# A change to a kernel

A Trainium2 kernel in Tile for eight cores. Each change is traced through the code before it is run; then its result is given, and at the end why.

## The inputs

From the reference program:

~~~python
kernel_name = 'mk_perceiver_d1_seqx_r8_755cec'
~~~

The reference program's inputs, by name, type and shape, before any split over the cores:

~~~text
x: bfloat16 [16, 64, 512]
ctx_4096: bfloat16 [16, 128, 512]
L0_xattn_Wq: bfloat16 [512, 4096]
L0_xattn_Wk: bfloat16 [512, 512]
L0_xattn_Wv: bfloat16 [512, 512]
L0_xattn_Wo: bfloat16 [4096, 512]
L0_attn_wq: bfloat16 [512, 512]
L0_attn_wk: bfloat16 [512, 512]
L0_attn_wv: bfloat16 [512, 512]
L0_attn_wo: bfloat16 [512, 512]
L0_ffn_router_weight: bfloat16 [64, 512]
L0_ffn_router_bias: bfloat16 [64]
L0_ffn_expert_bias: bfloat16 [64, 512]
~~~

## The kernel

This version passes the check below.

~~~python
import numpy as np
import ml_dtypes
import concourse.bass as bass
from concourse import mybir
from concourse.libnrt import (
    TRN2_NUM_CORES_PER_NODE as NODE,
    PhysicalAddress,
    get_dma_mask_from_physical,
    logical_to_physical_core_id,
)
BF = mybir.dt.bfloat16
F32 = mybir.dt.float32
ALU = mybir.AluOpType
ACTF = mybir.ActivationFunctionType
AX = mybir.AxisListType
NEG = -1.0e30
PIECES = (slice(0, 256), slice(256, 512))
RECV = [((1, 2), 0, 256), ((4, 5), 0, 256), ((3, 6), 0, 256), ((4, 5), 256, 512), ((1, 2), 256, 512),
        ((3, 6), 256, 512), ((7,), 0, 512)]
def input_shard_spec():
    return {
        "x": (("core_a", "core_b", "hbm"), None, None),
        "ctx_4096": (("core_a", "core_b", "hbm"), None, None),
    }
def _tables():
    inv = 1.0 / 10000.0 ** (np.arange(0, 16, 2).astype(np.float32) / 16)
    p = np.arange(128)
    t = np.arange(128) % 64
    f = inv[(p % 16) // 2][:, None] * t[None, :].astype(np.float32)
    cos = np.cos(f)
    sin = np.sin(f) * np.where(p % 2 == 0, -1.0, 1.0)[:, None]
    perm = np.zeros((128, 128), np.float32)
    perm[p, p ^ 1] = 1.0
    opar = np.concatenate([np.tile((p // 16) % 2 == t, (128, 1)) for t in range(2)], 1).astype(np.float32)
    ident = np.eye(128, dtype=np.float32)
    q = np.arange(128) % 64
    k = np.arange(64)
    cmask = np.where(k[None, :] <= q[:, None], 0.0, NEG)
    return np.concatenate([ident, perm, cos, sin, opar, cmask], 1).astype(ml_dtypes.bfloat16)
def _plan(logical, node_id_4):
    phys = [logical_to_physical_core_id(logical - logical % 8 + r, node_id_4 & 1, trn_type="TRN2") for r in range(8)]
    masks = [get_dma_mask_from_physical(p, phys[0]) for p in phys]
    return logical % 8, PhysicalAddress.from_phys(phys[0]), masks
def kernel(tc, ins, outs):
    nc = tc.nc
    cb_d = nc.inline_tensor(_tables(), name="cbt")
    V, S, T, G = nc.vector, nc.scalar, nc.tensor, nc.gpsimd
    S.preload_act_table_set("natural_log_exp_and_others")
    with (
        tc.sbuf_pool(name="w", bufs=1) as wp,
        tc.sbuf_pool(name="wk", bufs=2) as kp,
        tc.sbuf_pool(name="st", bufs=4) as sp,
        tc.psum_pool(name="psy", bufs=1) as py,
    ):
        x = wp.tile([128, 512], BF, name="x")
        ctx = wp.tile([128, 2, 512], BF, name="ctx")
        idt = wp.tile([128, 128], BF, name="idt")
        cb = wp.tile([128, 704], BF, name="cb")
        wk = wp.tile([128, 4, 512], BF, name="wk")
        wv = wp.tile([128, 4, 512], BF, name="wv")
        wq = [[wp.tile([128, 4, 512], BF, name=f"wq{g}_{i}") for i in range(2)] for g in range(4)]
        wo = [[wp.tile([128, 4, 512], BF, name=f"wo{g}_{i}") for i in range(2)] for g in range(4)]
        wqr = ins["L0_xattn_Wq"].rearrange("(c p) n -> p c n", p=128)
        wor = ins["L0_xattn_Wo"].rearrange("(c p) n -> p c n", p=128)
        r4 = lambda n: ins[n].rearrange("(c p) n -> p c n", p=128)
        ld = nc.sync.dma_start
        ld(out=idt[:], in_=cb_d[:, 0:128])
        ld(out=ctx[:, 0, :], in_=ins["ctx_4096"][0])
        ld(out=x[:], in_=ins["x"].rearrange("b s d -> (b s) d"))
        ld(out=ctx[:, 1, :], in_=ins["ctx_4096"][1])
        for h in range(2):
            ld(out=wk[:, 2 * h:2 * h + 2, :], in_=r4("L0_xattn_Wk")[:, 2 * h:2 * h + 2, :])
        def ld_wq(g, i):
            o = g * 1024 + i * 512
            ld(out=wq[g][i][:], in_=wqr[:, :, o:o + 512])
        def ld_wo(g, i):
            o = g * 8 + i * 4
            k = 2 if g == 2 else 4
            for h in range(0, 4, k):
                ld(out=wo[g][i][:, h:h + k, :], in_=wor[:, o + h:o + h + k, :])
        rw = wp.tile([64, 512], BF, name="rw")
        ld(out=rw[:], in_=ins["L0_ffn_router_weight"][:, :])
        ld_wq(0, 0)
        ld_wq(0, 1)
        ld(out=wv[:], in_=r4("L0_xattn_Wv"))
        ld_wq(1, 0)
        ld_wq(1, 1)
        aw = {}
        aw["wo"] = wp.tile([128, 4, 512], BF, name="awo")
        for c in range(4):
            ld(out=aw["wo"][c * 32:(c + 1) * 32, :, :],
               in_=ins["L0_attn_wo"][c * 128:(c + 1) * 128, :].rearrange("(r q) n -> q r n", q=32))
        ld_wq(2, 0)
        ld_wq(2, 1)
        woT = wp.tile([128, 16, 128], BF, name="woT")
        nc.sync.dma_start_transpose(woT[:], aw["wo"][:].rearrange("p r n -> p (r n)"))
        ld_wo(0, 0)
        ld_wq(3, 0)
        ld_wo(0, 1)
        ld_wq(3, 1)
        for n in ("wk", "wq", "wv"):
            aw[n] = wp.tile([128, 4, 512], BF, name="a" + n)
        def ld_aw(n):
            for h in range(2):
                ld(out=aw[n][:, 2 * h:2 * h + 2, :], in_=r4("L0_attn_" + n)[:, 2 * h:2 * h + 2, :])
        ld_wo(1, 0)
        ld_wo(1, 1)
        ld_aw("wk")
        ld_wo(2, 0)
        ld_wo(2, 1)
        ld_wo(3, 0)
        ld(out=cb[:], in_=cb_d[:, 128:832])
        ld_wo(3, 1)
        ld_aw("wq")
        rbB = wp.tile([128, 64], BF, name="rbB")
        eb = wp.tile([64, 512], BF, name="eb")
        ld_aw("wv")
        ld(out=eb[:], in_=ins["L0_ffn_expert_bias"][:, :])
        ld(out=rbB[:], in_=ins["L0_ffn_router_bias"][:].unsqueeze(0).to_broadcast([128, 64]))
        ident = idt[:]
        perm = cb[:, 0:128]
        cosT = cb[:, 128:256]
        sinT = cb[:, 256:384]
        opar = cb[:, 384:640]
        cmask = cb[:, 640:704]
        epsc = wp.tile([128, 1], F32, name="epsc")
        V.memset(epsc[:], 1e-5)
        onem = wp.tile([128, 128], BF, name="onem")
        V.memset(onem[:], -1.0 / 512)
        BUFS = {"a": 2, "s": 2, "pt": 1, "ot": 1, "m": 2, "t": 2, "z": 3}
        cur = [None]
        def bank(tag, shape, dt=F32, bufs=None):
            bufs = BUFS[tag]
            return cur[0].tile(shape, dt, tag=tag, name=tag, bufs=bufs)
        def ln_stats(src):
            st = sp.tile([128, 6], F32, name="bst")
            mv = sp.tile([128, 2], F32, name="mv")
            V.bn_stats(out=st[:], in_=src)
            V.bn_aggr(out=mv[:], in_=st[:])
            rstd = sp.tile([128, 1], F32, name="rstd")
            S.activation(rstd[:], mv[:, 1:2], ACTF.Ln, bias=epsc[:])
            S.activation(rstd[:], rstd[:], ACTF.Exp, scale=-0.5)
            return mv, rstd
        def ln_apply(out, src, mv, rstd):
            V.tensor_scalar(out, src, mv[:, 0:1], rstd[:], op0=ALU.subtract, op1=ALU.mult)
        def transpose4(dst_fn, src, tag="a"):
            pt = bank(tag, [128, 4, 128], BF)
            for c in range(4):
                T.transpose(pt[:, c, :], src[:, c * 128:(c + 1) * 128], ident)
            dst_fn(pt)
        vz = [[wp.tile([128, 512], BF, name=f"vz{b}_{i}") for i in range(2)] for b in range(2)]
        for b in range(2):
            G.memset(vz[b][0][64:128, :], 0.0)
            G.memset(vz[b][1][0:64, :], 0.0)
        hsT = wp.tile([128, 4, 384], BF, name="hsT")
        xn = wp.tile([128, 512], BF, name="xn")
        vs = wp.tile([128, 2, 512], BF, name="vs")
        kt = wp.tile([128, 4, 384], BF, name="kt")
        ys = [py.tile([128, 4, 128], F32, name=f"y{i}") for i in range(2)]
        yj = lambda j: ys[j // 2][:, j % 2, :]
        sc = 1.0 / np.sqrt(128.0)
        qts, otss, pbs, ptsd = {}, {}, {}, {}
        def A(g, i):
            if i == 0:
                qts[g] = kp.tile([128, 2, 8, 64], BF, name="qt")
            ps = bank("a", [128, 4, 2, 64], bufs=1)
            for h in range(4):
                for c in range(4):
                    T.matmul(ps[:, h, :, :], wq[g][i][:, c, h * 128:(h + 1) * 128],
                             hsT[:, c, 128:256], start=(c == 0), stop=(c == 3))
            S.activation(qts[g][:, :, i * 4:(i + 1) * 4, :], ps[:].rearrange("p h b s -> p b h s"), ACTF.Copy, scale=sc)
        def B(u, halves=(0, 1)):
            g, b = divmod(u, 2)
            c0 = 0 if b == 0 else 256
            l0 = 128 + b * 64
            pbs.setdefault(u, [])
            for half in halves:
                ss = bank("s", [128, 2, 192])
                for j in range(2):
                    hp = half * 2 + j
                    q = qts[g][:, b, 2 * hp:2 * hp + 2, :]
                    if j == b:
                        T.matmul(ss[:, j, :], q, kt[:, g, b * 192:(b + 1) * 192], start=(j == 0), stop=True, skip_group_check=True)
                    else:
                        co, lo = (0, 128) if j == 0 else (64, 0)
                        T.matmul(ss[:, j, co:co + 128], q, kt[:, g, c0:c0 + 128], start=(j == 0), stop=True, skip_group_check=True)
                        T.matmul(ss[:, j, lo:lo + 64], q, kt[:, g, l0:l0 + 64], start=False, stop=True, skip_group_check=True)
                nm = sp.tile([128, 2], F32, name="nm")
                V.tensor_reduce(nm[:], ss[:], axis=AX.X, op=ALU.max, negate=True)
                sm = sp.tile([128, 2], F32, name="sm")
                pb = kp.tile([128, 2, 192], BF, name="pb", bufs=6)
                pbs[u].append(pb)
                for j in range(2):
                    S.activation(pb[:, j, :], ss[:, j, :], ACTF.Exp, bias=nm[:, j:j + 1], scale=1.0,
                                 accum_out=sm[:, j:j + 1])
                rs = sp.tile([128, 2], F32, name="rs")
                V.reciprocal(rs[:], sm[:])
                for j in range(2):
                    V.tensor_scalar(pb[:, j, :], pb[:, j, :], rs[:, j:j + 1], None, op0=ALU.mult)
        def C(u):
            pt = bank("pt", [128, 6, 128], BF)
            for half in range(2):
                p = pbs[u][half][:].rearrange("p j k -> p (j k)")
                for blk, lo in ((2 * half, 0), (4 + half, 128), (2 * half + 1, 256)):
                    T.transpose(pt[:, blk, :], p[:, lo:lo + 128], ident)
            ptsd[u] = kp.tile([128, 6, 128], BF, name="pts")
            V.tensor_copy(ptsd[u][:], pt[:])
        def D(u):
            g, b = divmod(u, 2)
            if b == 0:
                otss[g] = kp.tile([128, 8, 2, 64], BF, name="ots")
            ot = bank("ot", [128, 2, 2, 128])
            T.matmul(ot[:].rearrange("p a j q -> p (a j q)"), vs[:, b, g * 128:(g + 1) * 128],
                     ptsd[u][:, 0:4, :].rearrange("p k q -> p (k q)"), start=True, stop=False, skip_group_check=True)
            for j in range(2):
                T.matmul(ot[:, :, j, :], vz[b][j][:, g * 128:(g + 1) * 128], ptsd[u][:, 4:6, :], start=False, stop=True,
                         skip_group_check=True)
            S.copy(otss[g][:, :, b, :], ot[:].rearrange("p a j (h s) -> p (a j h) s", h=2))
        def E0():
            for j in range(4):
                T.matmul(yj(j), x[:, j * 128:(j + 1) * 128], ident, start=(j % 2 == 0), stop=False, skip_group_check=True)
        def E(g, i, js=range(4), bs=slice(0, 2)):
            n = (bs.stop - bs.start) * 64
            for j in js:
                for h in range(4):
                    T.matmul(yj(j)[:, bs.start * 64:bs.stop * 64], wo[g][i][:, h, j * 128:(j + 1) * 128],
                             otss[g][:, i * 4 + h, bs, :], start=False,
                             stop=(g == 3 and i == 1 and h == 3), skip_group_check=True)
        every = [wp.tile([128, len(g), hi - lo], BF, name=f"every{i}") for i, (g, lo, hi) in enumerate(RECV)]
        for t in every:
            G.memset(t[:], 0.0)
        vbd = wp.tile([128, 2, 16, 32], BF, name="vbd")
        G.memset(vbd[:], 0.0)
        onesbd = wp.tile([128, 32], BF, name="onesbd")
        G.memset(onesbd[:], 0.0)
        G.memset(onesbd[0:64, 0:16], 1.0)
        G.memset(onesbd[64:128, 16:32], 1.0)
        h0 = wp.tile([128, 512], F32, name="h0")
        h1 = wp.tile([128, 512], F32, name="h1")
        wsum = wp.tile([128, 512], BF, name="wsum")
        G.tensor_tensor(h0[:], aw["wk"][:, 0, :], aw["wk"][:, 1, :], op=ALU.add)
        G.tensor_tensor(h1[:], aw["wk"][:, 2, :], aw["wk"][:, 3, :], op=ALU.add)
        G.tensor_tensor(wsum[:], h0[:], h1[:], op=ALU.add)
        rwc = wp.tile([64, 512], BF, name="rwc")
        rwT = wp.tile([128, 4, 64], BF, name="rwT")
        gw = wp.tile([128, 4, 64], BF, name="gw")
        def RT():
            pr = bank("a", [128, 4, 64], BF)
            for c in range(4):
                T.transpose(pr[:, c, :], rwc[:, c * 128:(c + 1) * 128], ident[0:64, 0:64])
            S.copy(rwT[:], pr[:])
        def GW():
            pg = bank("a", [128, 4, 64])
            for r in range(4):
                for j in range(4):
                    T.matmul(pg[:, r, :], woT[:, 4 * r + j, :], rwT[:, j, :],
                             start=(j == 0), stop=(j == 3))
            S.copy(gw[:], pg[:])
        ss = {}
        def M(r):
            ss[r] = bank(("a", "a", "ot", "pt")[r], [128, 8, 64])
            T.matmul(ss[r][:], ident, cmask.unsqueeze(1).to_broadcast([128, 8, 64]), start=True, stop=False, skip_group_check=True)
        with tc.psum_pool(name="psa", bufs=1) as pa, tc.manual_schedule(engines={mybir.EngineType.PE}):
            cur[0] = pa
            junk = bank("pt", [128, 128])
            def warm(n):
                for _ in range(n):
                    T.matmul(junk[:], onem[:], onem[:], start=True, stop=True)
            warm(22)
            transpose4(lambda pt: S.copy(hsT[:, :, 0:128], pt[:]), ctx[:, 0, :], "s")
            warm(4)
            transpose4(lambda pt: V.tensor_copy(hsT[:, :, 256:384], pt[:]), ctx[:, 1, :], "s")
            warm(4)
            mv, rstd = ln_stats(x[:])
            ln_apply(xn[:], x[:], mv, rstd)
            rst = sp.tile([64, 6], F32, name="rst")
            rmv = sp.tile([64, 2], F32, name="rmv")
            V.bn_stats(out=rst[:], in_=rw[:])
            V.bn_aggr(out=rmv[:], in_=rst[:])
            V.tensor_scalar(rwc[:], rw[:], rmv[:, 0:1], None, op0=ALU.subtract)
            def VV(t):
                ps = bank(("ot", "ot", "pt")[t], [128, 512])
                lo = (0, 256, 128)[t]
                for c in range(4):
                    T.matmul(ps[:], hsT[:, c, lo:lo + 128], wv[:, c, :], start=(c == 0), stop=(c == 3))
                if t < 2:
                    V.tensor_copy(vs[:, t, :], ps[:])
                else:
                    vl = wp.tile([128, 512], BF, name="vl")
                    S.copy(vl[:], ps[:])
                    for b, eng in ((0, V), (1, G)):
                        for j in range(2):
                            eng.tensor_copy(vz[b][j][j * 64:(j + 1) * 64, :], vl[b * 64:(b + 1) * 64, :])
            kps = [bank(t, [128, 384]) for t in ("s", "s", "a", "a")]
            for cs in ((0, 1), (2, 3)):
                if cs[0]:
                    transpose4(lambda pt: V.tensor_copy(hsT[:, :, 128:256], pt[:]), xn[:], "ot")
                for lo in (0, 256):
                    for g in range(4):
                        for c in cs:
                            T.matmul(kps[g][:, lo:lo + 128], wk[:, c, g * 128:(g + 1) * 128], hsT[:, c, lo:lo + 128],
                                     start=(c == 0 and lo == 0), stop=(c == 3), skip_group_check=True)
            for n, g in enumerate((2, 0, 3, 1)):
                for c in range(4):
                    T.matmul(kps[g][:, 128:256], wk[:, c, g * 128:(g + 1) * 128], hsT[:, c, 128:256], start=False, stop=(c == 3),
                             skip_group_check=True)
                if n % 2 == 0:
                    S.copy(kt[:, g, :], kps[g][:])
                else:
                    V.tensor_copy(kt[:, g, :], kps[g][:])
            A(0, 0)
            A(0, 1)
            B(0, (0,))
            VV(0)
            B(0, (1,))
            VV(2)
            E0()
            A(1, 0)
            B(1)
            VV(1)
            C(0)
            A(1, 1)
            D(0)
            for u in range(2, 8):
                g, b = divmod(u, 2)
                B(u)
                if u == 3:
                    RT()
                if u == 7:
                    GW()
                C(u - 1)
                if g < 3:
                    A(g + 1, b)
                if u >= 3:
                    E((u - 3) // 2, (u - 3) % 2)
                D(u - 1)
            E(2, 1)
            C(7)
            b0, b1 = slice(0, 1), slice(1, 2)
            E(3, 0, bs=b0)
            M(0)
            D(7)
            E(3, 1, bs=b0)
            M(1)
            for js in ((0, 1), (2, 3)):
                E(3, 0, js, b1)
                E(3, 1, js, b1)
            xT = wp.tile([128, 4, 128], BF, name="xT")
            for h in range(2):
                S.copy(xT[:, 2 * h:2 * h + 2, :], ys[h][:, 0:2, :])
            kq = {n: bank("s", [128, 4, 128]) for n in ("wk", "wq")}
            def KQ(n, cs, js):
                src = xT if n == "wk" else xcT
                for c in cs:
                    for j in js:
                        T.matmul(kq[n][:, c, :], aw[n][:, j, c * 128:(c + 1) * 128], src[:, j, :],
                                 start=(j == 0 and c == 0), stop=(n == "wq" and j == 3), skip_group_check=True)
            def KQm():
                for c in range(4):
                    T.matmul(kq["wk"][:, c, :], wsum[:, c * 128:(c + 1) * 128], nmB[:], start=False, stop=True, skip_group_check=True)
            KQ("wk", range(4), (0, 1))
            mb = bank("pt", [128, 128])
            for j in range(4):
                T.matmul(mb[:], onem[:], xT[:, j, :], start=(j == 0), stop=(j == 3))
            nmB = wp.tile([128, 128], BF, name="nmB")
            S.copy(nmB[:], mb[:])
            xcT = wp.tile([128, 4, 128], BF, name="xcT")
            V.tensor_tensor(xcT[:], xT[:], nmB[:].unsqueeze(1).to_broadcast([128, 4, 128]), op=ALU.add)
            x2 = ys[0][:].rearrange("p j t -> p (j t)")
            x2t = ys[1]
            for j in range(4):
                T.matmul(x2[:, j * 128:(j + 1) * 128], xT[:, j, :], ident, start=(j == 0), stop=False, skip_group_check=True)
            st1 = sp.tile([128, 6], F32, name="bst")
            mv = sp.tile([128, 2], F32, name="mv")
            V.bn_stats(out=st1[:], in_=x2)
            V.bn_aggr(out=mv[:], in_=st1[:])
            rstd = sp.tile([128, 1], F32, name="rstd")
            rs4 = sp.tile([128, 1], F32, name="rs4")
            drs = wp.tile([128, 128], BF, name="drs")
            KQ("wk", range(4), (2, 3))
            KQm()
            raw = {n: wp.tile([128, 4, 128], BF, name="raw" + n) for n in ("wk", "wq")}
            rot = {n: wp.tile([128, 4, 128], BF, name="rot" + n) for n in ("wk", "wq")}
            ke = wp.tile([128, 4, 2, 128], BF, name="ke")
            rsP = wp.tile([128, 2, 128], BF, name="rsP")
            b2 = lambda a: a.unsqueeze(1).to_broadcast([128, 2, 128])
            def evac_raw(n, h, eng):
                dst, src = raw[n][:, 2 * h:2 * h + 2, :], kq[n][:, 2 * h:2 * h + 2, :]
                eng.copy(dst, src) if eng is S else eng.tensor_copy(dst, src)
            pps, t1s = {}, {}
            def perm_mm(n, h, bk):
                pps[n, h] = bk if bk is x2t else bank(bk, [128, 2, 128])
                T.matmul(pps[n, h][:, 0:2, :].rearrange("p a t -> p (a t)"), perm,
                         raw[n][:, 2 * h:2 * h + 2].rearrange("p a t -> p (a t)"), start=True, stop=True)
            def cos_term(n, h, eng):
                t1s[n, h] = kp.tile([128, 2, 128], BF, name="t1", bufs=4)
                eng.tensor_tensor(t1s[n, h][:], raw[n][:, 2 * h:2 * h + 2], b2(cosT), op=ALU.mult)
            def rotate(n, h, viaact):
                t2 = kp.tile([128, 2, 128], BF, name="t2", bufs=4)
                src = pps[n, h][:, 0:2, :]
                if viaact:
                    sw = kp.tile([128, 2, 128], BF, name="sw", bufs=4)
                    S.copy(sw[:], src)
                    src = sw[:]
                V.tensor_tensor(t2[:], src, b2(sinT), op=ALU.mult)
                return t2
            def rot_sum(n, h, t2):
                V.tensor_tensor(rot[n][:, 2 * h:2 * h + 2], t1s[n, h][:], t2[:], op=ALU.add)
            def keys(h):
                sl = slice(2 * h, 2 * h + 2)
                V.tensor_tensor(ke[:, sl], rot["wk"][:, sl].unsqueeze(2).to_broadcast([128, 2, 2, 128]),
                                rsP[:].unsqueeze(1).to_broadcast([128, 2, 2, 128]), op=ALU.mult)
            evac_raw("wk", 0, S)
            evac_raw("wk", 1, V)
            S.activation(rstd[:], mv[:, 1:2], ACTF.Ln, bias=epsc[:])
            S.activation(rstd[:], rstd[:], ACTF.Exp, scale=-0.5)
            S.activation(drs[:], ident, ACTF.Copy, scale=rstd[:])
            KQ("wq", (0, 1), range(4))
            cos_term("wk", 0, G)
            cos_term("wk", 1, G)
            perm_mm("wk", 0, x2t)
            KQ("wq", (2,), range(4))
            perm_mm("wk", 1, "ot")
            rot_sum("wk", 0, rotate("wk", 0, False))
            rot_sum("wk", 1, rotate("wk", 1, True))
            KQ("wq", (3,), range(4))
            rp = bank("pt", [128, 2, 128])
            for t in range(2):
                T.matmul(rp[:, t, :], opar[:, t * 128:(t + 1) * 128], drs[:], start=True, stop=True)
            S.copy(rsP[:], rp[:])
            evac_raw("wq", 0, S)
            evac_raw("wq", 1, S)
            keys(0)
            keys(1)
            cos_term("wq", 0, G)
            pv_ = bank("s", [128, 512])
            def VJ(j):
                T.matmul(pv_[:], xcT[:, j, :], aw["wv"][:, j, :], start=(j == 0), stop=(j == 3))
            VJ(0)
            VJ(1)
            perm_mm("wq", 0, x2t)
            VJ(2)
            perm_mm("wq", 1, "pt")
            cos_term("wq", 1, G)
            rot_sum("wq", 0, rotate("wq", 0, True))
            rot_sum("wq", 1, rotate("wq", 1, True))
            G.tensor_scalar(rs4[:], rstd[:], 0.25, None, op0=ALU.mult)
            VJ(3)
            M(2)
            M(3)
            pv = pv_[:].rearrange("p (j t d) -> p j t d", t=2, d=16)
            for b in range(2):
                for t in range(2):
                    S.activation(vbd[t * 64:(t + 1) * 64, b, :, t * 16:(t + 1) * 16], pv[b * 64:(b + 1) * 64, :, t, :],
                                 ACTF.Copy, scale=rstd[b * 64:(b + 1) * 64, :])
            ps_, pos_ = {}, {}
            onT = wp.tile([128, 4, 128], BF, name="onT")
            lg = x2t[:].rearrange("p j t -> p (j t)")[:, 0:64]
            def SC(c):
                for b in range(2):
                    for r in range(4):
                        T.matmul(ss[r][b * 64:(b + 1) * 64, 2 * c:2 * c + 2, :], rot["wq"][32 * r:32 * r + 32, c, b * 64:(b + 1) * 64],
                                 ke[32 * r:32 * r + 32, c, :, b * 64:(b + 1) * 64], start=False, stop=False, skip_group_check=True)
            def NR(r):
                ps_[r] = sp.tile([128, 8], BF, name="nm8")
                V.tensor_reduce(ps_[r][:], ss[r][:], axis=AX.X, op=ALU.max, negate=True)
            def NX(r):
                T.matmul(ss[r][:], ident, ps_[r][:].unsqueeze(2).to_broadcast([128, 8, 64]), start=False, stop=True, skip_group_check=True)
                p = kp.tile([128, 4, 128], BF, name="p", bufs=4)
                S.activation(p[:].rearrange("p c k -> p (c k)"), ss[r][:].rearrange("p h k -> p (h k)"), ACTF.Exp, scale=rs4[:])
                ps_[r] = p
            def TP(r):
                pt = bank("s", [128, 4, 128], BF)
                for c in range(4):
                    T.transpose(pt[:, c, :], ps_[r][:, c, :], ident)
                pT = kp.tile([128, 4, 128], BF, name="pT", bufs=4)
                V.tensor_copy(pT[:], pt[:])
                ps_[r] = pT
            def PV(r):
                po = bank(("a", "a", "ot", "pt")[r], [128, 2, 128])
                for c in range(4):
                    T.matmul(po[c * 32:(c + 1) * 32, 1, :], onesbd[:], ps_[r][:, c, :], start=True, stop=True)
                    for b in range(2):
                        T.matmul(po[c * 32:(c + 1) * 32, 0, b * 64:(b + 1) * 64], vbd[:, b, c * 4 + r, :],
                                 ps_[r][:, c, b * 64:(b + 1) * 64], start=True, stop=True)
                rs = kp.tile([128, 128], F32, name="rs8", bufs=4)
                S.activation(rs[:], po[:, 1, :], ACTF.Ln)
                pos_[r] = (po, rs)
            def IV(r):
                S.activation(pos_[r][1][:], pos_[r][1][:], ACTF.Exp, scale=-1.0)
            def RC(r):
                po, rs = pos_[r]
                V.tensor_tensor(onT[:, r, :], po[:, 0, :], rs[:], op=ALU.mult)
            def W(r):
                T.matmul(x2, onT[:, r, :], aw["wo"][:, r, :], start=False, stop=(r == 3), skip_group_check=True)
                T.matmul(lg, onT[:, r, :], gw[:, r, :], start=False, stop=(r == 3), skip_group_check=True)
            with tc.manual_schedule(engines={mybir.EngineType.DVE, mybir.EngineType.Activation}):
                for c in range(4):
                    SC(c)
                for j in range(4):
                    T.matmul(lg, xT[:, j, :], rwT[:, j, :], start=(j == 0), stop=False, skip_group_check=True)
                junk = bank("s", [128, 512])
                def busy(n):
                    for _ in range(n):
                        T.matmul(junk[:], ident, xT[:].rearrange("p j t -> p (j t)"), start=True, stop=True)
                busy(2)
                for r in range(3):
                    NR(r)
                    NX(r)
                    if r < 2:
                        busy(1)
                NR(3)
                TP(0)
                NX(3)
                TP(1)
                TP(2)
                PV(0)
                IV(0)
                TP(3)
                RC(0)
                PV(1)
                PV(2)
                IV(1)
                RC(1)
                PV(3)
                IV(2)
                RC(2)
                W(0)
                W(1)
                IV(3)
                RC(3)
                W(2)
                W(3)
                junk = bank("s", [128, 512])
                busy(9)
                mv, rstd = ln_stats(x2)
                x2s = wp.tile([128, 512], F32, name="x2s")
                S.copy(x2s[:], x2)
                lgn = wp.tile([128, 64], F32, name="lgn")
                V.scalar_tensor_tensor(lgn[:], lg, rstd[:], rbB[:], op0=ALU.mult, op1=ALU.add)
                nm = sp.tile([128, 1], F32, name="nmr")
                V.tensor_reduce(nm[:], lgn[:], axis=AX.X, op=ALU.max, negate=True)
                e = wp.tile([128, 64], F32, name="e")
                se = sp.tile([128, 1], F32, name="se")
                S.activation(e[:], lgn[:], ACTF.Exp, bias=nm[:], accum_out=se[:])
                m8 = sp.tile([128, 8], F32, name="m8")
                V.max(out=m8[:], in_=lgn[:])
                rep = wp.tile([128, 64], F32, name="rep")
                V.match_replace(out=rep[:], in_to_replace=m8[:], in_values=lgn[:], imm_value=-3.0e38)
                nmr = sp.tile([128, 1], F32, name="nmrs")
                V.scalar_tensor_tensor(nmr[:], mv[:, 0:1], -1.0, rstd[:], op0=ALU.mult, op1=ALU.mult)
                rse = sp.tile([128, 1], F32, name="rse")
                V.reciprocal(rse[:], se[:])
                wd = wp.tile([128, 64], BF, name="wd")
                ws = sp.tile([128, 1], F32, name="ws")
                V.scalar_tensor_tensor(wd[:], rep[:], -3.0e38, e[:], op0=ALU.is_equal, op1=ALU.mult, accum_out=ws[:])
                pw = bank("ot", [64, 128], BF)
                T.transpose(pw[:], wd[:], ident)
                r2 = sp.tile([128, 1], F32, name="r2")
                V.tensor_tensor(r2[:], rse[:], rstd[:], op=ALU.mult)
                rn = sp.tile([128, 1], F32, name="rn")
                V.tensor_tensor(rn[:], rse[:], nmr[:], op=ALU.mult)
                a1 = sp.tile([128, 1], F32, name="a1")
                V.tensor_scalar(a1[:], ws[:], r2[:], 1.0, op0=ALU.mult, op1=ALU.add)
                bb = sp.tile([128, 1], F32, name="bb")
                V.tensor_tensor(bb[:], ws[:], rn[:], op=ALU.mult)
                wdT = wp.tile([64, 128], BF, name="wdT")
                V.tensor_copy(wdT[:], pw[:])
                t = wp.tile([128, 512], F32, name="t")
                fin = wp.tile([128, 512], BF, name="fin")
                pms = []
                for cs in PIECES:
                    pm = bank("a", [128, cs.stop - cs.start])
                    T.matmul(pm[:], wdT[:], eb[:, cs], start=True, stop=True)
                    pms.append(pm)
                V.tensor_scalar(t[:, PIECES[0]], x2s[:, PIECES[0]], a1[:], bb[:], op0=ALU.mult, op1=ALU.add)
                S.activation(t[:, PIECES[1]], x2s[:, PIECES[1]], ACTF.Identity, scale=a1[:], bias=bb[:])
                for cs, pm in zip(PIECES, pms):
                    V.scalar_tensor_tensor(fin[:, cs], pm[:], rse[:], t[:, cs], op0=ALU.mult, op1=ALU.add)
        orow = lambda g, lo, hi: outs[0].rearrange("(r b) s d -> (b s) r d", b=2)[:, g[0]:g[-1] + 1:max(1, g[-1] - g[0]), lo:hi]
        nc.sync.dma_start(out=orow((0,), 0, 512), in_=fin[:].unsqueeze(1))
        inside = lambda cs, lo, hi: lo <= cs.start and cs.stop <= hi
        group = [list(range(8))]
        with tc.collective(replica_groups=group, shared_outs=[t[:] for t in every], sems=len(RECV)) as cc:
            for arm in tc.SwitchCoreId([mybir.EngineType.Pool], n=4 * NODE):
                rank, dst, masks = _plan(arm.logical, arm.node_id_4)
                if rank == 0:
                    cc.wait_entry_barrier(synchronizes=[t[:] for t in every])
                    for i, (g, lo, hi) in enumerate(RECV):
                        n = sum(inside(cs, lo, hi) for cs in PIECES)
                        cc.wait_inc(cc.sems[i], n * sum(masks[r].bit_count() for r in g), acquire=[every[i][:]])
                else:
                    for cs in PIECES:
                        i = next(i for i, (g, lo, hi) in enumerate(RECV) if rank in g and inside(cs, lo, hi))
                        g, lo, _ = RECV[i]
                        cc.remote_dma(every[i][:, g.index(rank), cs.start - lo:cs.stop - lo], fin[:, cs], remote_sem=cc.sems[i],
                                      pid=dst.pnc, routing_id=dst.rid, dma_engine_mask=masks[rank])
        for (g, lo, hi), t in zip(RECV, every):
            nc.sync.dma_start(out=orow(g, lo, hi), in_=t[:])
~~~

## The check

Each version is built for the chip and then run in the instruction-level simulator with its race detector on. The run must end, and the outputs must be finite and agree with the reference within bounds. A version can fail by a data race, a semaphore race, a deadlock, NaN or inf, wrong values, a read of memory that it has not written, or a refusal by the build. The simulator fills memory that was never written with NaN and refuses most reads of bytes that still belong to an earlier tile. Tile gives a tile its slot at its first write; tiles of one tag take their slots in the order in which the code first writes them, while other ready work may be reordered; a deadlock over slots is found when the kernel is built.

## Change 1, to the kernel above

~~~diff
--- before.py
+++ after.py
@@ -132,12 +132,15 @@
         def bank(tag, shape, dt=F32, bufs=None):
             bufs = BUFS[tag]
             return cur[0].tile(shape, dt, tag=tag, name=tag, bufs=bufs)
-        def ln_stats(src):
+        def ln_stats(src, pool=False):
             st = sp.tile([128, 6], F32, name="bst")
             mv = sp.tile([128, 2], F32, name="mv")
             V.bn_stats(out=st[:], in_=src)
             V.bn_aggr(out=mv[:], in_=st[:])
             rstd = sp.tile([128, 1], F32, name="rstd")
+            if pool:
+                G.tensor_scalar(rstd[:], mv[:, 1:2], 1e-5, -0.5, op0=ALU.add, op1=ALU.pow)
+                return mv, rstd
             S.activation(rstd[:], mv[:, 1:2], ACTF.Ln, bias=epsc[:])
             S.activation(rstd[:], rstd[:], ACTF.Exp, scale=-0.5)
             return mv, rstd
@@ -533,7 +536,7 @@
                 W(3)
                 junk = bank("s", [128, 512])
                 busy(9)
-                mv, rstd = ln_stats(x2)
+                mv, rstd = ln_stats(x2, True)
                 x2s = wp.tile([128, 512], F32, name="x2s")
                 S.copy(x2s[:], x2)
                 lgn = wp.tile([128, 64], F32, name="lgn")
~~~

### Trace

1. The diff, hunk by hunk.
 - Hunk 1 gives `ln_stats` a parameter `pool=False`. With `pool` true, the two ScalarE instructions (Ln, Exp) are skipped and one GpSimd `tensor_scalar` writes `rstd` [128,1] F32 from `mv[:, 1:2]`, with immediates 1e-5 (add) and -0.5 (pow). Pool `sp`, names `bst`, `mv`, `rstd`, 4 bufs each.
 - Hunk 2 makes the late call `ln_stats(x2, True)`. `x2` is the PSUM view of `ys[0]`.

2. Memory legality of the GpSimd operands. `mv = sp.tile([128, 2], F32, name="mv")` and `rstd` come from `tc.sbuf_pool(name="st", bufs=4)`, so both are SBUF. The Trainium skill's PSUM page bars GpSimd from PSUM; in `ln_stats` only `V.bn_stats(out=st[:], in_=src)` reads `x2`, and that is VectorE. Input start is byte 4 of an 8-byte tile, a multiple of 4, so it is aligned. Both operands start at partition 0. Closed.

3. Is the op pair legal on GpSimd? The passing code already uses `G.tensor_scalar(rs4[:], rstd[:], 0.25, None, op0=ALU.mult)`, a single multiply with an immediate. The new form adds a second op, `ALU.pow`. The Trainium skill does not say which ALU ops GpSimd's `tensor_scalar` takes; it describes the elementwise path as computing in fp32 in software on the cores. No printed line refuses `pow`. This remains an open doubt of support, not a finding.

4. The value. Old: Ln(var + 1e-5), where `bias=epsc[:]` holds 1e-5, then Exp with scale -0.5, giving (var+1e-5)^-0.5. New: (var + 1e-5) raised to -0.5. For op0 then op1 the order is (in op0 s0) op1 s1, the order `ln_apply` relies on with subtract then mult. With var = 1, both give 0.999995. Base is positive: a variance is nonnegative and eps is added, so no NaN from a negative base. Closed as equal.

5. Who writes `mv` before the read? `V.bn_aggr(out=mv[:], in_=st[:])` writes both columns; the GpSimd read follows in program order. Tile tracks the read after write across engines and emits the wait. The DVE/GpSimd shared port is a lock that costs time, not data. Closed.

6. Does the manual schedule matter? The block is `tc.manual_schedule(engines={mybir.EngineType.DVE, mybir.EngineType.Activation})` inside one for PE. Pool is in neither, so the new instruction is scheduled by Tile. Could a Pool instruction ahead of it in its queue wait on something later? Earlier Pool work: memsets, `cos_term` on G, `G.tensor_scalar(rs4...)`, the `vz` copies for b=1. Their inputs are all produced before attention. Later Pool work includes the SwitchCoreId arm, which needs `fin` for ranks 1 to 7 and incoming data for rank 0.

7. Can Pool's collective block be placed ahead of the new op, closing a cycle? For a sender, `cc.remote_dma(..., fin[:, cs], ...)` reads `fin`, which depends on `rstd` through `lgn`, `r2` and `a1`; the new op is therefore a dependency ancestor of it. On rank 0 the block is the same traced construct, holding all arms, so the same dependency orders it after. `cc.wait_entry_barrier` sits in the arm too. No cycle found.

8. Slots of `rstd`, 4 bufs. First writes: first `ln_stats`, then the K/Q `rstd`, then the late one: three tiles under that name, in four slots. `mv` likewise has three, `bst` three. The new `rstd` tile has its first write on Pool instead of ScalarE; no reuse is needed, so no release is waited for. Closed.

9. DVE and ScalarE order after the removal. `V.bn_aggr`, then `S.copy(x2s[:], x2)` on ScalarE, no longer behind Ln and Exp. `x2` is read by both `bn_stats` (DVE) and `S.copy` (ACT) in one bank. The old code had Ln waiting on `bn_aggr`, which kept the two reads apart. Now `S.copy` may be ready while `bn_stats` reads. Is that a collision? Tile's bank tracker serializes any same-bank pair of two engines within a tensor, and both reads are of `ys[0]`, so the copy waits for `bn_stats`. Closed by that tracker.

10. Consumers of the new `rstd`: `V.scalar_tensor_tensor(lgn[:], lg, rstd[:], rbB[:], ...)`, `nmr`, `r2`. All are DVE reads of a Pool write, so a cross-engine wait is emitted; `lg` is PSUM bank `ys[1]`, finished by `W(3)`. The removed ScalarE pair took only reads of `epsc`, still used by the others; the Exp of `e` keeps the same table set. Closed.

11. Weighing. Values agree, slots fit, and dependencies are tracked. The riskiest new access is `S.copy(x2s[:], x2)` no longer behind `bn_aggr`, closed by the per-bank serialization. The remaining doubt is whether the builder takes `pow` on GpSimd. The forecast is a pass, with a build refusal as the alternative.

Verdict before the run: it passes the check (chance of passing: 83 in 100).

### Result

The version was refused by the build.

~~~text
AssertionError: tensor_scalar on nc.gpsimd: op0=add and op1=pow must each be one of bypass, add, subtract, mult, max, min, is_equal, is_gt, is_ge, is_le, is_lt, the Pool engine's TENSOR_SCALAR op set (neuron-cc: NCC_IXCG966 "Instruction engine check failed (Pool)"; a bit-vector op pair is a Vector-engine-only form there, NCC_IBIR766). not_equal and the bit-vector ops run on nc.vector.tensor_scalar; divide, pow, mod and abs_max on neither engine's tensor_scalar
~~~

## Trying a fix

The message refuses `tensor_scalar` on `nc.gpsimd` with `op0=add` and `op1=pow`. That is change 1's `G.tensor_scalar(rstd[:], mv[:, 1:2], 1e-5, -0.5, op0=ALU.add, op1=ALU.pow)`. `add` is in the Pool set and `pow` is not; neither engine's `tensor_scalar` takes it, so moving the line to `V` would not help. Step 3 left this as a doubt. The other Pool `tensor_scalar`, for `rs4`, uses only `mult`. This repair forms (var + 1e-5)^-0.5 on Pool from admitted ops. Newton's step f(1.5 - 0.5 r f²) needs only `mult` and `add`. The earlier `rstd`, taken of `x2` before attention, is a seed; r is the new variance plus 1e-5 times its square. A `max` at 0.4 keeps the first factor positive.

~~~diff
--- before.py
+++ after.py
@@ -133,5 +133,5 @@
             bufs = BUFS[tag]
             return cur[0].tile(shape, dt, tag=tag, name=tag, bufs=bufs)
-        def ln_stats(src, pool=False):
+        def ln_stats(src, seed=None):
             st = sp.tile([128, 6], F32, name="bst")
             mv = sp.tile([128, 2], F32, name="mv")
@@ -139,6 +139,19 @@
             V.bn_aggr(out=mv[:], in_=st[:])
             rstd = sp.tile([128, 1], F32, name="rstd")
-            if pool:
-                G.tensor_scalar(rstd[:], mv[:, 1:2], 1e-5, -0.5, op0=ALU.add, op1=ALU.pow)
+            if seed is not None:
+                ratio = sp.tile([128, 1], F32, name="nratio")
+                fac = sp.tile([128, 1], F32, name="nfac")
+                stp = sp.tile([128, 1], F32, name="nstp")
+                G.tensor_scalar(ratio[:], mv[:, 1:2], 1e-5, None, op0=ALU.add)
+                G.tensor_tensor(ratio[:], ratio[:], seed[:], op=ALU.mult)
+                G.tensor_tensor(ratio[:], ratio[:], seed[:], op=ALU.mult)
+                G.tensor_scalar(fac[:], ratio[:], -0.5, 1.5, op0=ALU.mult, op1=ALU.add)
+                G.tensor_scalar(fac[:], fac[:], 0.4, None, op0=ALU.max)
+                for _ in range(4):
+                    G.tensor_tensor(stp[:], fac[:], fac[:], op=ALU.mult)
+                    G.tensor_tensor(stp[:], stp[:], ratio[:], op=ALU.mult)
+                    G.tensor_scalar(stp[:], stp[:], -0.5, 1.5, op0=ALU.mult, op1=ALU.add)
+                    G.tensor_tensor(fac[:], fac[:], stp[:], op=ALU.mult)
+                G.tensor_tensor(rstd[:], fac[:], seed[:], op=ALU.mult)
                 return mv, rstd
             S.activation(rstd[:], mv[:, 1:2], ACTF.Ln, bias=epsc[:])
@@ -537,5 +550,5 @@
                 junk = bank("s", [128, 512])
                 busy(9)
-                mv, rstd = ln_stats(x2, True)
+                mv, rstd = ln_stats(x2, rstd)
                 x2s = wp.tile([128, 512], F32, name="x2s")
                 S.copy(x2s[:], x2)
~~~

Every Pool op is now `add`, `mult` or `max`, all in the admitted set, and every operand is a [128, 1] F32 slice in SBUF. The seed stays live in one of four `rstd` slots, and three small tags are added. The new risk is convergence: the steps converge for r below about 18, and for r between 0.1 and 10 five updates leave an error well under one in a thousand. A larger change of variance or a hidden build rule remains possible. Chance of passing: 87 in 100.

The patched version passed the check.

The pass confirms that the build accepts this Pool chain, its `mult` and `add` pairs included, and that the values hold on the check's inputs; the patched version was not run on a chip. The patch cures the fault. It trades a direct power for 22 Pool instructions whose accuracy depends on r. "well under one in a thousand" is false at r = 0.1, where five updates leave about 2.6 in a thousand.

## Why change 1 failed

The rule that decides the case comes from the builder's assertion: both ops of a `tensor_scalar` on `nc.gpsimd` must lie in that engine's listed set, and the call is refused as it is traced. Shapes, slots and schedule play no part. Before the change the late call formed the power with Ln and Exp on ScalarE, so no `tensor_scalar` carried it.

On a chip. The build refuses this version, so no program exists and nothing reaches a chip.

The trace in hindsight. The forecast went wrong in step 11's weighing. Step 3 found the right place, `op1=ALU.pow` on GpSimd, and noted that the passing code there has only a single multiply. It left an open doubt, which step 11 weighed as a minor alternative to a pass. The kernel gave no support for acceptance either: before the change it nowhere uses `ALU.pow`, and every reciprocal square root in it goes through Ln and Exp on ScalarE. The message gives the explicit list of allowed ops; the kernel's code alone could raise the suspicion but not prove it.

Step 6 leaves out the three `G.tensor_tensor` adds that make `wsum`; nothing turned on it. Its claim that the arm needs incoming data for rank 0 is false: `cc.wait_inc` only declares the count, executes nothing and does not hold Pool, and it is the later DMAs that read `every` that wait. Step 10 is loose where it says that the removed pair took only reads of `epsc`, since the Ln also read `mv[:, 1:2]`; neither point touches the refusal.

Step 4's arithmetic holds for the power that was asked for. The patched version approximates that value by iteration instead of computing it in one op.

To carry over. When a change moves arithmetic to GpSimd's `tensor_scalar`, check each of `op0` and `op1` against that instruction's op set; `pow` is refused there and on VectorE's `tensor_scalar`, while a Newton chain of `add`, `mult` and `max` from a near seed passed in this kernel.
